# A change to a kernel

A Trainium2 kernel in Tile for eight cores. Each change is traced through the code before it is run; then its result is given, and at the end why.

## The inputs

From the reference program:

~~~python
kernel_name = 'mk_recurrent_d1_jaxref_r8_fec977'
~~~

The reference program's inputs, by name, type and shape, before any split over the cores:

~~~text
L0_attn_x: bfloat16 [1, 2048, 128]
L0_attn_Wq: bfloat16 [128, 128]
L0_attn_Wk: bfloat16 [128, 128]
L0_attn_Wv: bfloat16 [128, 128]
L0_attn_Wo: bfloat16 [128, 128]
L0_attn_gamma: bfloat16 [128]
L0_attn_beta: bfloat16 [128]
L0_ffn_ln1_w: bfloat16 [128]
L0_ffn_ln2_w: bfloat16 [128]
L0_ffn_Wq: bfloat16 [128, 128]
L0_ffn_bq: bfloat16 [128]
L0_ffn_Wk: bfloat16 [128, 32]
L0_ffn_bk: bfloat16 [32]
L0_ffn_Wv: bfloat16 [128, 32]
L0_ffn_bv: bfloat16 [32]
L0_ffn_qn_w: bfloat16 [8]
L0_ffn_kn_w: bfloat16 [8]
L0_ffn_Wg: bfloat16 [8, 8]
L0_ffn_bg: bfloat16 [8]
L0_ffn_Wo: bfloat16 [128, 128]
L0_ffn_bo: bfloat16 [128]
L0_ffn_Wr: bfloat16 [128, 8]
L0_ffn_br: bfloat16 [8]
L0_ffn_W1: bfloat16 [8, 128, 512]
L0_ffn_b1: bfloat16 [8, 512]
L0_ffn_W2: bfloat16 [8, 256, 128]
L0_ffn_b2: bfloat16 [8, 128]
~~~

## The kernel

This version passes the check below.

~~~python
import numpy as np
import ml_dtypes
import concourse.bass as bass
from concourse import mybir
from contextlib import ExitStack
F32 = mybir.dt.float32
BF16 = mybir.dt.bfloat16
I32 = mybir.dt.int32
U32 = mybir.dt.uint32
ALU = mybir.AluOpType
ACTF = mybir.ActivationFunctionType
AX = mybir.AxisListType
ET = mybir.EngineType
SC = float(1.0 / np.sqrt(8.0))
BIG = 3.0e38
GUARD = 60.0
VORD = [0, 1, 15, 2, 14, 3, 13, 4, 12, 5, 11, 6, 10, 7, 9, 8]
VPOS = {kt: i for i, kt in enumerate(VORD)}
NA = 4
def input_shard_spec():
    return {}
def _tables():
    p = np.arange(128)
    r = p % 32
    cm = np.zeros((128, 8), np.float32)
    cm[:, 0] = r // 8 == 0
    cm[:, 1] = r // 8 == 1
    cm[:, 2] = (r == 16) | (r == 17)
    iota8 = np.broadcast_to(np.arange(8, dtype=np.float32), (128, 8))
    bones = (p[:, None] // 8 == p[None, :] // 8).astype(np.float32) * (r[:, None] < 16)
    hm16 = (p[:, None] // 8 == np.arange(16)[None, :]).astype(np.float32)
    ident = np.eye(128, dtype=np.float32)
    cf = np.concatenate([cm, iota8, hm16, ident], 1).astype(np.float32)
    inv = 1.0 / 10000.0 ** (np.arange(0, 8, 2, dtype=np.float32) / 8)
    t = np.arange(2048, dtype=np.float32)
    fr = np.outer(t, inv.astype(np.float32)).astype(np.float32)
    cos, sin = np.cos(fr).astype(np.float32), np.sin(fr).astype(np.float32)
    cos8 = np.concatenate([cos, cos], 1)
    sin8 = np.concatenate([-sin, sin], 1)
    rep = (p[None, :] % 8 == np.arange(8)[:, None]).astype(np.float32)
    pc = np.zeros((8, 128, 84), np.float32)
    for c in range(8):
        for e in range(2):
            tt = 8 * (128 * e + p) + c
            pc[c, :, 8 * e : 8 * e + 8] = cos8[tt]
            pc[c, :, 16 + 8 * e : 24 + 8 * e] = sin8[tt]
            tt = 256 * c + 128 * e + p
            pc[c, :, 48 + 8 * e : 56 + 8 * e] = cos8[tt]
            pc[c, :, 64 + 8 * e : 72 + 8 * e] = sin8[tt]
        pc[c, :, 80] = c
        pc[c, :, 32:48] = p[:, None] <= 8 * np.arange(16)[None, :] + c
    return cf, ident, rep, pc, bones
def _pack(units):
    full = [b for u in units for b in u if b["w"] * b["U"] == 512]
    half = [b for u in units for b in u if b["w"] * b["U"] == 256]
    ch = []
    rest = {0: 0, 1: 4, 2: 2}[len(full) % 3]
    while len(full) > rest:
        ch.append(full[:3])
        full = full[3:]
    if not full and len(half) == 4 and len(ch) > 15:
        full = ch.pop(-2) + ch.pop()
        ch += [full[:2] + half[:1], full[2:4] + half[1:2], full[4:5] + half[2:3], full[5:] + half[3:]]
        full, half = [], []
    while full:
        ch.append(full[:2] + half[:1])
        full, half = full[2:], half[1:]
    while half:
        n = 3 if len(half) == 3 else 2
        ch.append(half[:n])
        half = half[n:]
    return ch
def _paired(nk, t0, q0, U):
    W = 16 * nk
    units = []
    for k in range(nk // 2 + 1):
        w = W if 2 * k < nk else W // 2
        pieces = [(t0 + k, q0 + 16 * k, W - 16 * k, 0, True)]
        if 0 < 2 * k < nk:
            pieces.append((t0 + nk - k, q0 + W - 16 * k, 16 * k, W - 16 * k, True))
        units.append([dict(u=(t0, k), g=g, U=U, w=w, pieces=pieces) for g in range(4)])
    return units
def seg_chunks(kind):
    if kind == "A":
        return _pack(_paired(16, 0, 0, 2))
    if kind == "F0":
        return _pack(_paired(8, 0, 0, 4))
    units = [[dict(u=(0, k), g=g, U=4, w=128, pieces=[(k, 128, 128, 0, False)]) for g in range(4)] for k in range(8)]
    return _pack(units + _paired(8, 8, 128, 4))
class _Streamed:
    def __init__(self, eng):
        self.eng, self.cols = eng, 0.0
    def matmul(self, out, lhsT, rhs, **kw):
        n = 1
        for d in out.shape[1:]:
            n *= int(d)
        self.cols += n * int(lhsT.shape[0]) / 128 * (0.25 if "tile_position" in kw else 1.0)
        return self.eng.matmul(out, lhsT, rhs, **kw)
    def transpose(self, out, in_, ident):
        self.cols += int(in_.shape[0])
        return self.eng.transpose(out, in_, ident)
def kernel(tc, ins, outs):
    nc = tc.nc
    out = outs[0]
    cf_np, id_np, rep_np, pc_np, bones_np = _tables()
    bf = ml_dtypes.bfloat16
    cf_d = nc.inline_tensor(cf_np, name="cf_tab")
    id_d = nc.inline_tensor(id_np.astype(bf), name="id_tab")
    rep_d = nc.inline_tensor(rep_np.astype(bf), name="rep_tab")
    bones_d = nc.inline_tensor(bones_np.astype(bf), name="bones_tab")
    pc_d = nc.inline_tensor(pc_np, name="pc_tab")
    I = lambda n: ins["L0_" + n]
    x2 = I("attn_x")[:, :, :].rearrange("o t d -> (o t) d")
    V, S, G, PE = nc.vector, nc.scalar, nc.gpsimd, _Streamed(nc.tensor)
    with ExitStack() as st:
        cp = st.enter_context(tc.sbuf_pool(name="cp", bufs=1))
        wp = st.enter_context(tc.sbuf_pool(name="wp", bufs=2))
        pp = st.enter_context(tc.sbuf_pool(name="pp", bufs=7))
        sp = st.enter_context(tc.psum_pool(name="sp", bufs=2))
        mp = st.enter_context(tc.psum_pool(name="mp", bufs=1))
        ap_ = st.enter_context(tc.psum_pool(name="accp", bufs=1))
        st.enter_context(tc.manual_schedule(engines={ET.PE, ET.Activation, ET.DVE, ET.Pool}))
        T = lambda shape, dt, name: cp.tile(shape, dt, name=name)
        pid = nc.sync.partition_id()
        xk = T([128, 2, 128], BF16, "xk")
        xc = x2.rearrange("(c e p) d -> c p e d", c=8, p=128)
        nc.sync.dma_start(out=xk[:], in_=xc[bass.ds(pid, 1)].rearrange("o p e d -> (o p) e d"))
        xl = T([128, 2, 128], BF16, "xl")
        x8 = x2.rearrange("(e p c) d -> c p e d", c=8, p=128)
        nc.sync.dma_start(out=xl[:], in_=x8[bass.ds(pid, 1)].rearrange("o p e d -> (o p) e d"))
        pc = T([128, 84], F32, "pc")
        nc.sync.dma_start(out=pc[:], in_=pc_d[bass.ds(pid, 1)].rearrange("o p f -> (o p) f"))
        def ld(q, shape, dt, name, src):
            t = T(shape, dt, name)
            q.dma_start(out=t[:], in_=src)
            return t
        idb = ld(S, [128, 128], BF16, "idb", id_d[:, :])
        wk_ = ld(S, [128, 128], BF16, "wk_", I("attn_Wk")[:, :])
        wq_ = ld(S, [128, 128], BF16, "wq_", I("attn_Wq")[:, :])
        cf = ld(S, [128, cf_np.shape[1]], F32, "cf", cf_d[:, :])
        S.preload_act_table_set("natural_log_exp_and_others")
        wf = T([128, 192], BF16, "wf")
        nc.sync.dma_start(out=wf[:, 0:128], in_=I("ffn_Wq")[:, :])
        nc.sync.dma_start(out=wf[:, 128:160], in_=I("ffn_Wk")[:, :])
        nc.sync.dma_start(out=wf[:, 160:192], in_=I("ffn_Wv")[:, :])
        wv_ = ld(nc.sync, [128, 128], BF16, "wv_", I("attn_Wv")[:, :])
        ln1 = ld(G, [128, 1], BF16, "ln1", I("ffn_ln1_w")[:].unsqueeze(1))
        bqkv = T([128, 192], BF16, "bqkv")
        G.dma_start(out=bqkv[:, 0:128], in_=I("ffn_bq")[:].partition_broadcast(128))
        G.dma_start(out=bqkv[:, 128:160], in_=I("ffn_bk")[:].partition_broadcast(128))
        G.dma_start(out=bqkv[:, 160:192], in_=I("ffn_bv")[:].partition_broadcast(128))
        qn = ld(nc.sync, [128, 8], BF16, "qn", I("ffn_qn_w")[:].partition_broadcast(128))
        kn = ld(nc.sync, [128, 8], BF16, "kn", I("ffn_kn_w")[:].partition_broadcast(128))
        bone, bm0, bm1 = cf[:, 2:3], cf[:, 0:1], cf[:, 1:2]
        iota8, hm16, idf = cf[:, 8:16], cf[:, 16:32], cf[:, 32:160]
        zb = T([128, 512], BF16, "zb")
        V.memset(zb[:], 0.0)
        eps = T([128, 3], F32, "eps")
        V.memset(eps[:, 0:1], 1e-5)
        V.memset(eps[:, 1:2], 1e-6)
        V.memset(eps[:, 2:3], 1e-11)
        eps5, eps6, eps11 = eps[:, 0:1], eps[:, 1:2], eps[:, 2:3]
        wkT = T([128, 2, 4, 32], BF16, "wkT")
        wqT = T([128, 2, 4, 32], BF16, "wqT")
        V.memset(wkT[:], 0.0)
        V.memset(wqT[:], 0.0)
        ktok = T([128, 2, 4, 32], BF16, "ktok")
        V.memset(ktok[:], 0.0)
        V.memset(ktok[:, :, :, 16:18], 1.0)
        VA = T([128, 16, 16, 9], BF16, "VA")
        VF = T([128, 16, 4, 9], BF16, "VF")
        V.memset(VA[:, :, :, 8:9], 1.0)
        qtok = T([128, 2, 4, 4, 32], BF16, "qtok")
        V.memset(qtok[:], 0.0)
        onesm = T([128, 128], BF16, "onesm")
        V.memset(onesm[:], 1.0 / 128)
        ones1 = T([1, 128], BF16, "ones1")
        V.memset(ones1[:], 1.0)
        class LN:
            def __init__(self, x, nm):
                self.x = x
                self.mv = T([128, 2, 2], F32, "mv" + nm)
                self.rs = T([128, 2], F32, "rs" + nm)
                self.r1 = T([128, 2], F32, "r1" + nm)
                self.o = T([128, 2, 128], BF16, "xn" + nm)
                self.st6 = T([128, 2, 6], F32, "st6" + nm)
                self.l5 = T([128, 2], F32, "l5" + nm)
                self.l6 = T([128, 2], F32, "l6" + nm)
            def stats(self):
                for e in range(2):
                    V.bn_stats(self.st6[:, e, :], self.x[:, e, :])
                for e in range(2):
                    V.bn_aggr(self.mv[:, e, :], self.st6[:, e, :])
            def rstd(self):
                S.activation(self.l5[:], self.mv[:, :, 1], ACTF.Ln, bias=eps5)
                S.activation(self.l6[:], self.mv[:, :, 1], ACTF.Ln, bias=eps11, scale=1.0 + 1e-6)
                S.activation(self.rs[:], self.l5[:], ACTF.Exp, scale=-0.5)
            def norm(self):
                for e in range(2):
                    V.tensor_scalar(
                        self.o[:, e, :], self.x[:, e, :], self.mv[:, e, 0:1], self.rs[:, e : e + 1],
                        ALU.subtract, ALU.mult,
                    )
                V.tensor_tensor(self.l5[:], self.l5[:], self.l6[:], ALU.subtract)
            def rms(self):
                S.activation(self.r1[:], self.l5[:], ACTF.Exp, scale=0.5)
        lk, lq = LN(xk, "k"), LN(xl, "q")
        mvl, rsl = lq.mv, lq.rs
        ps0 = sp.tile([128, 3, 512], F32, name="ps0", tag="s")
        ps1 = sp.tile([128, 3, 512], F32, name="ps1", tag="s")
        psF = mp.tile([128, 2, 192], F32, name="psF", tag="m")
        psKQ = ap_.tile([128, 512], F32, name="psKQ", tag="acc")
        def warm(n, o, fresh=True):
            for _ in range(n):
                PE.matmul(o, zb[:, 0:128], zb[:], start=fresh, stop=fresh, skip_group_check=not fresh)
        psK, psQ = ps0[:, 1, 0:256], ps0[:, 2, 0:256]
        wps = ps0[:, 0, :].bitcast(BF16)
        pt = ps1[:, 0, 0:256].bitcast(BF16)
        pwv = ps1[:, 2, 0:64].bitcast(BF16)
        xnTk = T([128, 256], BF16, "xnTk")
        xnTq = T([128, 256], BF16, "xnTq")
        K0L = T([128, 256], BF16, "K0L")
        K1L = T([128, 260], BF16, "K1L")
        QA = T([128, 2, 2, 256], BF16, "QA")
        wfs = T([128, 192], BF16, "wfs")
        wvT = T([128, 128], BF16, "wvT")
        qkv = T([128, 2, 192], F32, "qkv")
        kfl = T([128, 256], BF16, "kfl")
        mask = T([128, 16], BF16, "mask")
        qkw = T([128, 8], F32, "qkw")
        QF = T([128, 4, 256], BF16, "QF")
        xnG = T([128, 8, 256], BF16, "xnG")
        K0G = T([128, 8, 256], BF16, "K0G")
        K1G = T([128, 8, 260], BF16, "K1G")
        kfG = T([128, 8, 256], BF16, "kfG")
        ALLG = [list(range(8))]
        flat = lambda t, p: t[:, p].rearrange("c g x -> c (g x)")
        G.memset(K1L[:, 256:260], 0.0)
        warm(4, ps1[:, 1, :])
        PE.transpose(wps[:, 0:128], wk_[:], idb[:])
        PE.transpose(wps[:, 128:256], wq_[:], idb[:])
        S.copy(wkT[:, :, :, 0:16], wps[:, 0:128].rearrange("c (g p x) -> c p g x", g=4, p=2))
        S.copy(wqT[:, :, :, 0:16], wps[:, 128:256].rearrange("c (g p x) -> c p g x", g=4, p=2))
        warm(4, ps1[:, 1, :])
        lk.stats()
        lk.rstd()
        lq.stats()
        lq.rstd()
        lk.norm()
        lk.rms()
        for e in range(2):
            PE.transpose(pt[:, 128 * e : 128 * e + 128], lk.o[:, e, :], idb[:])
        V.tensor_copy(xnTk[:], pt[:, 0:256])
        PE.matmul(psK, flat(wkT, 0), xnTk[:], start=True, stop=True)
        lq.norm()
        lq.rms()
        V.tensor_scalar(K0L[:], psK, bone, None, ALU.add)
        for e in range(2):
            PE.transpose(pt[:, 256 + 128 * e : 384 + 128 * e], lq.o[:, e, :], idb[:])
        S.copy(xnTq[:], pt[:, 256:512])
        V.tensor_scalar(wfs[:], wf[:], ln1[:], None, ALU.mult)
        for e in range(2):
            PE.matmul(psF[:, e, 128:192], xnTk[:, 128 * e : 128 * e + 128], wfs[:, 128:192], start=True, stop=True)
        PE.matmul(psQ, flat(wqT, 0), xnTq[:], start=True, stop=True)
        S.activation(QA[:, 0, 0, :], psQ, ACTF.Copy, scale=bm0)
        S.activation(QA[:, 0, 1, :], psQ, ACTF.Copy, scale=bm1)
        exch = ExitStack()
        cc = exch.enter_context(
            tc.collective(replica_groups=ALLG, shared_outs=[xnG[:], K0G[:], kfG[:], K1G[:]], sems=4)
        )
        def gather(i, dst, src):
            cc.remote_dma_broadcast_einops(dst[:], src[:], remote_sem=cc.sems[i], repeat="R p f -> S p R f")
            cc.wait_inc(cc.sems[i], 16, acquire=[dst[:]])
        gather(0, K0G, K0L)
        gather(1, xnG, xnTk)
        for e in range(2):
            PE.matmul(psF[:, e, 0:128], xnTq[:, 128 * e : 128 * e + 128], wfs[:, 0:128], start=True, stop=True)
        PE.transpose(pwv, wv_[:], idb[:])
        S.copy(wvT[:].rearrange("p (h d) -> p h d", d=8), pwv.rearrange("p (d h) -> p h d", h=16))
        PE.matmul(psKQ[:, 0:256], flat(wkT, 1), xnTk[:], start=True, stop=True)
        PE.matmul(psKQ[:, 256:512], flat(wqT, 1), xnTq[:], start=True, stop=True)
        warm(3, ps1[:, 1, :])
        S.activation(K1L[:, 0:256], psKQ[:, 0:256], ACTF.Identity, bias=bone)
        S.activation(QA[:, 1, 0, :], psKQ[:, 256:512], ACTF.Copy, scale=bm0)
        S.activation(QA[:, 1, 1, :], psKQ[:, 256:512], ACTF.Copy, scale=bm1)
        def proj(r1, cols):
            for e in range(2):
                V.scalar_tensor_tensor(
                    qkv[:, e, cols], psF[:, e, cols], r1[:, e : e + 1], bqkv[:, cols], ALU.mult, ALU.add
                )
        class Rope:
            def __init__(self, lo, hi, co):
                H = (hi - lo) // 8
                self.n = n = 2 * H * 8
                self.t1 = T([128, n], F32, f"rt1{lo}")
                self.t2 = T([128, n], F32, f"rt2{lo}")
                self.ms = T([128, 2 * H], F32, f"ms{lo}")
                self.sv = qkv[:, :, lo:hi].rearrange("p e (h d) -> p e h d", d=8)
                self.v4 = lambda t: t[:].rearrange("p (e h d) -> p e h d", e=2, d=8)
                bc = lambda a: a.rearrange("p (e d) -> p e d", e=2).unsqueeze(2).to_broadcast([128, 2, H, 8])
                self.cb, self.sb = bc(pc[:, co : co + 16]), bc(pc[:, co + 16 : co + 32])
            def rot_a(self, eng):
                t1, t2, sv, sb = self.v4(self.t1), self.v4(self.t2), self.sv, self.sb
                eng.tensor_tensor(t2[:, :, :, 0:4], sv[:, :, :, 4:8], sb[:, :, :, 0:4], ALU.mult)
                eng.tensor_tensor(t2[:, :, :, 4:8], sv[:, :, :, 0:4], sb[:, :, :, 4:8], ALU.mult)
                V.tensor_tensor(t1, sv, self.cb, ALU.mult)
            def rot_b(self, w=None):
                V.tensor_tensor(self.t1[:], self.t1[:], self.t2[:], ALU.add)
                V.tensor_tensor(self.t2[:], self.t1[:], self.t1[:], ALU.mult)
                if w is not None:
                    t1f = self.t1[:].rearrange("p (a d) -> p a d", d=8)
                    G.tensor_tensor(t1f, t1f, w[:].unsqueeze(1).to_broadcast([128, self.n // 8, 8]), ALU.mult)
                V.tensor_reduce(self.ms[:], self.t2[:].rearrange("p (a d) -> p a d", d=8), AX.X, ALU.add)
            def rms(self):
                S.activation(self.ms[:], self.ms[:], ACTF.Ln, bias=eps6, scale=0.125)
                S.activation(self.ms[:], self.ms[:], ACTF.Exp, scale=-0.5)
                return self.v4(self.t1), self.ms[:].rearrange("p (e h) -> p e h", e=2)
        G.tensor_scalar(mask[:], pc[:, 32:48], BIG, None, ALU.mult)
        G.tensor_tensor(qkw[:], qn[:], kn[:], ALU.mult)
        rk, rq = Rope(128, 160, 48), Rope(0, 128, 0)
        proj(lk.r1, slice(128, 192))
        rk.rot_a(V)
        proj(lq.r1, slice(0, 128))
        rk.rot_b()
        k1, kms = rk.rms()
        V.tensor_copy(ktok[:, :, :, 8:16], qkv[:, :, 160:192].rearrange("p e (g d) -> p e g d", d=8))
        rq.rot_a(G)
        V.tensor_tensor(ktok[:, :, :, 0:8], k1, kms.unsqueeze(3).to_broadcast([128, 2, 4, 8]), ALU.mult)
        def q_tok():
            q1, qms = rq.v4(rq.t1), rq.ms[:].rearrange("p (e h) -> p e h", e=2)
            for e in range(2):
                V.tensor_tensor(
                    qtok[:, e, :, :, 0:8].rearrange("p j g d -> p g j d"),
                    q1[:, e].rearrange("p (g j) d -> p g j d", g=4),
                    qms[:, e].rearrange("p (g j) -> p g j", g=4).unsqueeze(3).to_broadcast([128, 4, 4, 8]),
                    ALU.mult,
                )
        def f_k():
            ps = mp.tile([128, 256], BF16, name="pkf", tag="m")
            for e in range(2):
                PE.transpose(ps[:, 128 * e : 128 * e + 128], ktok[:, e].rearrange("p g x -> p (g x)"), idb[:])
            V.tensor_copy(kfl[:], ps[:])
            gather(2, kfG, kfl)
        def f_q():
            ps = mp.tile([128, 4, 256], BF16, name="pqf", tag="m")
            for j in range(4):
                for e in range(2):
                    PE.transpose(ps[:, j, 128 * e : 128 * e + 128], qtok[:, e, j].rearrange("p g x -> p (g x)"), idb[:])
            V.tensor_copy(QF[:], ps[:])
        def f_v(half):
            ps = mp.tile([128, 8, 128], BF16, name="pvf", tag="m")
            for i in range(8):
                kt = 8 * half + i
                PE.transpose(ps[:, i, :], kfG[:, kt // 2, 128 * (kt % 2) : 128 * (kt % 2) + 128], idb[:])
            V.tensor_copy(
                VF[:, 8 * half : 8 * half + 8], ps[:].rearrange("p k (g x) -> p k g x", g=4)[:, :, :, 8:17]
            )
        def a_v(b, pool=mp, tag="m"):
            ps = pool.tile([128, 4, 128], F32, name="pva", tag=tag)
            for i in range(4):
                kt = VORD[4 * b + i]
                PE.matmul(ps[:, i, :], xnG[:, kt // 2, 128 * (kt % 2) : 128 * (kt % 2) + 128], wvT[:], start=True, stop=True)
            V.tensor_copy(VA[:, 4 * b : 4 * b + 4, :, 0:8], ps[:].rearrange("p k (h d) -> p k h d", d=8))
        col = lambda n, name: ld(nc.sync, [128, 1], BF16, name, I(n)[:].unsqueeze(1))
        bones = ld(nc.sync, [128, 128], BF16, "bones", bones_d[:, :])
        wo_ = ld(nc.sync, [128, 128], BF16, "wo_", I("attn_Wo")[:, :])
        gam = col("attn_gamma", "gam")
        bet = col("attn_beta", "bet")
        ln2 = col("ffn_ln2_w", "ln2")
        rep = ld(nc.sync, [8, 128], BF16, "rep", rep_d[:, :])
        wg9 = T([8, 9], BF16, "wg9")
        nc.sync.dma_start(out=wg9[:, 0:8], in_=I("ffn_Wg")[:, :])
        nc.sync.dma_start(out=wg9[:, 8:9], in_=I("ffn_bg")[:].unsqueeze(1))
        wof = ld(nc.sync, [128, 128], BF16, "wof", I("ffn_Wo")[:, :])
        wr = ld(nc.sync, [128, 8], BF16, "wr", I("ffn_Wr")[:, :])
        b1 = ld(nc.sync, [8, 512], BF16, "b1", I("ffn_b1")[:, :])
        b2 = ld(nc.sync, [8, 128], BF16, "b2", I("ffn_b2")[:, :])
        bo = ld(nc.sync, [128, 128], BF16, "bo", I("ffn_bo")[:].partition_broadcast(128))
        br = ld(nc.sync, [128, 8], BF16, "br", I("ffn_br")[:].partition_broadcast(128))
        w1 = T([128, 8, 512], BF16, "w1")
        w2 = T([128, 2, 8, 128], BF16, "w2")
        def big_loads():
            G.tensor_copy(w1[0:1, 0, 0:1], kfG[0:1, 7, 0:1])
            G.tensor_copy(w2[0:1, :, 0, 0], kfG[0:1, 7, 0:2])
            nc.sync.dma_start(out=w1[:], in_=I("ffn_W1")[:, :, :].rearrange("e d f -> d e f"))
            for c in range(2):
                nc.sync.dma_start(
                    out=w2[:, c], in_=I("ffn_W2")[:, 128 * c : 128 * c + 128, :].rearrange("e p d -> p e d")
                )
        woC = T([128, 128], BF16, "woC")
        bW = T([128, 128], F32, "bW")
        nbg = T([128, 1], F32, "nbg")
        bd = T([128, 16, 8], BF16, "bd")
        wrs = T([128, 8], F32, "wrs")
        xnb = T([128, 2, 128], F32, "xnb")
        betb = T([128, 128], BF16, "betb")
        def prep_a():
            ps = mp.tile([128, 128], BF16, name="pwo", tag="m")
            PE.transpose(ps[:], wo_[:], idb[:])
            woS = T([128, 128], BF16, "woS")
            woT = T([128, 128], BF16, "woT")
            V.tensor_scalar(woS[:], ps[:], gam[:], None, ALU.mult)
            V.tensor_copy(woT[:], ps[:])
            def more():
                ps2 = mp.tile([128, 2, 128], F32, name="pwc", tag="m")
                PE.matmul(ps2[:, 0, :], onesm[:], woS[:], start=True, stop=True)
                PE.matmul(ps2[:, 1, :], betb[:], woT[:], start=True, stop=True)
                V.tensor_tensor(woC[:], woS[:], ps2[:, 0, :], ALU.subtract)
                V.tensor_copy(bW[:], ps2[:, 1, :])
            return more
        def prep_f():
            pg = mp.tile([128, 9], F32, name="pg", tag="m")
            PE.matmul(pg[:], rep[:], wg9[:], start=True, stop=True)
            wgr = T([128, 9], F32, "wgr")
            V.tensor_copy(wgr[:], pg[:])
            V.tensor_scalar(nbg[:], wgr[:, 8:9], -1.0, None, ALU.mult)
            G.tensor_tensor(
                bd[:], wgr[:, 0:8].unsqueeze(1).to_broadcast([128, 16, 8]),
                hm16.unsqueeze(2).to_broadcast([128, 16, 8]), ALU.mult,
            )
            G.tensor_scalar(wrs[:], wr[:], ln2[:], None, ALU.mult)
            for e in range(2):
                G.tensor_scalar(xnb[:, e, :], xl[:, e, :], mvl[:, e, 0:1], rsl[:, e : e + 1], ALU.subtract, ALU.mult)
            G.tensor_tensor(xnb[:], xnb[:], bo[:].unsqueeze(1).to_broadcast([128, 2, 128]), ALU.add)
        OA = T([128, 2, 128], BF16, "OA")
        OF = T([128, 2, 128], F32, "OF")
        accA = T([128, 512], F32, "accA")
        chA, chF = seg_chunks("A"), [seg_chunks("F0"), seg_chunks("F1")]
        segs = [("A", 0, chA[:NA]), ("F", 0, chF[0]), ("F", 1, chF[1]), ("A", 0, chA[NA:]), ("A", 1, chA)]
        items = [(si, ch) for si, (_, _, chs) in enumerate(segs) for ch in chs]
        NI = len(items)
        seg0 = [sum(len(c) for _, _, c in segs[:i]) for i in range(len(segs) + 1)]
        Pt, pst = {}, {}
        def poff(ch, b):
            return sum(x["U"] * x["w"] for x in ch[:b])
        def scores(idx, lead=0):
            si, ch = items[idx]
            br_, p, _ = segs[si]
            if br_ == "A":
                kG, Q = (K0G if p == 0 else K1G), QA[:, p]
            else:
                kG, Q = kfG, QF[:]
            pst[idx] = ps = sp.tile([128, 3, 512], F32, name="ps", tag="s")
            warm(lead, ps[:, 0, :])
            todo = []
            for b, bk in enumerate(ch):
                rows = slice(32 * bk["g"], 32 * bk["g"] + 32)
                U, w = bk["U"], bk["w"]
                pv = ps[:, b, 0 : U * w].rearrange("p (u c) -> p u c", u=U)
                for i, (kt, q0, n, off, _) in enumerate(bk["pieces"]):
                    todo.append((i, pv[:, :, off : off + n], rows, kt, q0, n))
            for _, o, rows, kt, q0, n in sorted(todo, key=lambda x: x[0]):
                PE.matmul(
                    o, kG[rows, kt // 2, 128 * (kt % 2) : 128 * (kt % 2) + 128], Q[rows, :, q0 : q0 + n],
                    start=True, stop=True,
                )
        def expo(idx):
            si, ch = items[idx]
            ps = pst.pop(idx)
            Pt[idx] = P = pp.tile([128, 1536], BF16, name="P", tag="P")
            tot = poff(ch, len(ch))
            if all(bk["U"] * bk["w"] == 256 for bk in ch):
                iv, ov = ps[:, 0 : len(ch), 0:256], P[:, 0:tot].rearrange("p (b c) -> p b c", c=256)
            else:
                iv, ov = ps[:].rearrange("p b c -> p (b c)")[:, 0:tot], P[:, 0:tot]
            S.activation(ov, iv, ACTF.Exp, scale=SC)
        def masks(idx):
            ch = items[idx][1]
            P = Pt[idx]
            b0 = 0
            while b0 < len(ch):
                b1_ = b0
                while b1_ < len(ch) and ch[b1_]["u"] == ch[b0]["u"]:
                    b1_ += 1
                bk = ch[b0]
                nu = (b1_ - b0) * bk["U"]
                v = P[:, poff(ch, b0) : poff(ch, b1_)].rearrange("p (u c) -> p u c", c=bk["w"])
                for _, _, _, off, diag in bk["pieces"]:
                    if diag:
                        vv = v[:, :, off : off + 16]
                        V.tensor_tensor(
                            vv, vv, mask[:].unsqueeze(1).to_broadcast([128, nu, 16]), ALU.min
                        )
                b0 = b1_
        units = []
        for si, (_, _, chs) in enumerate(segs):
            by = {}
            for ci, ch in enumerate(chs):
                for b, bk in enumerate(ch):
                    by.setdefault(bk["u"], []).append((seg0[si] + ci, b))
            for k in sorted(by, key=lambda x: max(by[x])):
                units.append((max(t[0] for t in by[k]), si, by[k]))
        acc_of = {}
        def av(ui):
            _, si, blocks = units[ui]
            br_, p, _ = segs[si]
            if si not in acc_of:
                acc_of[si] = ap_.tile([128, 512], F32, name="acc", tag="acc")
                PE.matmul(acc_of[si][:], zb[:, 0:128], zb[:], start=True, stop=False, skip_group_check=True)
            a2 = acc_of[si][:].rearrange("p (u c) -> p u c", u=2 if br_ == "A" else 4)
            qb = 0 if br_ == "A" else 128 * p
            last = ui + 1 == len(units) or units[ui + 1][1] != si
            work = []
            for it, b in blocks:
                ch = items[it][1]
                bk = ch[b]
                g, U, w = bk["g"], bk["U"], bk["w"]
                o = poff(ch, b)
                pv = Pt[it][:, o : o + U * w].rearrange("p (u c) -> p u c", u=U)
                for i, (kt, q0, n, off, _) in enumerate(bk["pieces"]):
                    v = pv[:, :, off : off + n]
                    dst = a2[32 * g : 32 * g + 9, :, q0 - qb : q0 - qb + n]
                    if br_ == "F":
                        work.append((i, 0, dst, VF[:, kt, g, :], v, g))
                    else:
                        for u in range(2):
                            lhs = VA[:, VPOS[kt], 4 * g + 2 * p + u, :]
                            work.append((i, u, dst[:, u], lhs, v[:, u], g))
            work.sort(key=lambda x: (x[0], x[1]))
            for i, (_, _, o, l, r, g) in enumerate(work):
                PE.matmul(
                    o, l, r, start=False, stop=last and i == len(work) - 1,
                    skip_group_check=True, tile_position=(0, 32 * g),
                )
        def finish(si):
            br_, p, _ = segs[si]
            acc = acc_of[si]
            if si == 0:
                V.tensor_copy(accA[:], acc[:])
                return []
            dt_, idn = (F32, idf) if br_ == "F" else (BF16, idb[:])
            ot = wp.tile([128, 512], dt_, name="ot" + br_, tag="ot" + br_)
            if si == 3:
                V.tensor_tensor(ot[:], acc[:], accA[:], ALU.add)
            elif si == 4:
                S.copy(ot[:, 0:256], acc[:, 0:256])
                V.tensor_copy(ot[:, 256:512], acc[:, 256:512])
            else:
                V.tensor_copy(ot[:], acc[:])
            def trans(pool=mp, tag="m"):
                po = pool.tile([128, 4, 4, 32], dt_, name="po", tag=tag)
                for i in range(4):
                    PE.transpose(
                        po[:, i].rearrange("p g r -> p (g r)"), ot[:, 128 * i : 128 * i + 128], idn,
                    )
                rc = wp.tile([128, 4, 4], F32, name="rc", tag="rc")
                V.reciprocal(rc[:], po[:, :, :, 8])
                if br_ == "A":
                    Ov = OA[:].rearrange("p e (g j d) -> p e g j d", g=4, d=8)
                    for jj in range(2):
                        V.tensor_tensor(
                            Ov[:, :, :, 2 * p + jj, :], po[:, 2 * jj : 2 * jj + 2, :, 0:8],
                            rc[:, 2 * jj : 2 * jj + 2].unsqueeze(3).to_broadcast([128, 2, 4, 8]), ALU.mult,
                        )
                else:
                    V.tensor_tensor(
                        OF[:, p].rearrange("p (g j d) -> p j g d", g=4, d=8), po[:, :, :, 0:8],
                        rc[:].unsqueeze(3).to_broadcast([128, 4, 4, 8]), ALU.mult,
                    )
            return [trans]
        kn2 = T([128, 2], F32, "kn2")
        qn2 = T([128, 2], F32, "qn2")
        kmx = T([128, 2], F32, "kmx")
        sqk = T([128, 2, 256], BF16, "sqk")
        sqq = T([128, 2, 256], BF16, "sqq")
        flag = T([1, 1], I32, "flag")
        onec = T([128, 1], BF16, "onec")
        def guard_sqk():
            G.tensor_tensor(sqk[:, 0, :], K0L[:], K0L[:], ALU.mult)
            G.tensor_tensor(sqk[:, 1, :], K1L[:, 0:256], K1L[:, 0:256], ALU.mult)
        def guard_sqq():
            G.tensor_copy(betb[:], bet[:].to_broadcast([128, 128]))
            G.tensor_tensor(sqq[:], QA[:, :, 0, :], QA[:, :, 1, :], ALU.add)
            G.tensor_tensor(sqq[:], sqq[:], sqq[:], ALU.mult)
        def guard_k():
            ps = mp.tile([128, 2, 256], F32, name="pgk", tag="m")
            PE.matmul(ps[:].rearrange("p a b -> p (a b)"), bones[:], sqk[:].rearrange("p a b -> p (a b)"),
                      start=True, stop=True)
            V.tensor_reduce(kn2[:], ps[:], AX.X, ALU.max)
            V.tensor_copy(K1L[:, 256:258], kn2[:])
            gather(3, K1G, K1L)
            exch.close()
        def guard_q():
            ps = mp.tile([128, 2, 256], F32, name="pgq", tag="m")
            PE.matmul(ps[:].rearrange("p a b -> p (a b)"), bones[:], sqq[:].rearrange("p a b -> p (a b)"),
                      start=True, stop=True)
            V.tensor_reduce(qn2[:], ps[:], AX.X, ALU.max)
            G.memset(onec[:], 1.0)
        def guard_flag():
            V.tensor_reduce(kmx[:], K1G[:, :, 256:258].rearrange("p r c -> p c r"), AX.X, ALU.max)
            viol = T([128, 3], BF16, "viol")
            w2m = T([128, 8], F32, "w2m")
            V.tensor_tensor(w2m[:], qkw[:], qkw[:], ALU.mult)
            V.tensor_tensor(kmx[:], kmx[:], qn2[:], ALU.mult)
            wmx = T([128, 1], F32, "wmx")
            V.tensor_reduce(wmx[:], w2m[:], AX.X, ALU.max)
            V.tensor_scalar(viol[:, 0:2], kmx[:], 8.0 * GUARD * GUARD, None, ALU.is_gt)
            V.tensor_scalar(viol[:, 2:3], wmx[:], GUARD * GUARD / 8.0, None, ALU.is_gt)
            def total():
                ps = mp.tile([1, 4], F32, name="pfl", tag="m")
                PE.matmul(ps[:, 0:3], onec[:], viol[:], start=True, stop=True)
                fl = T([1, 1], F32, "fl")
                V.tensor_reduce(fl[:], ps[:, 0:3], AX.X, ALU.add)
                V.tensor_copy(flag[:], fl[:])
            return total
        def replay(c, ui):
            kidx = T([128, 1024], F32, "kidx")
            G.iota(kidx[:], [[1, 1024]], base=0, channel_multiplier=-8, allow_small_or_imprecise_dtypes=True)
            qidx = T([128, 256], F32, "qidx")
            G.iota(qidx[:], [[8, 256]], base=0, channel_multiplier=-1, allow_small_or_imprecise_dtypes=True)
            tcol = T([128, 16], F32, "tcol")
            G.iota(tcol[:], [[128, 16]], base=0, channel_multiplier=0, allow_small_or_imprecise_dtypes=True)
            V.tensor_scalar(tcol[:], tcol[:], pc[:, 80:81], None, ALU.subtract)
            mmk = T([128, 1024], BF16, "mmk")
            V.tensor_scalar(mmk[:], kidx[:], pc[:, 80:81], -1.0e30, ALU.is_gt, ALU.mult)
            KC = T([128, 4, 2048], BF16, "KC")
            QC = T([128, 8, 256], BF16, "QC")
            for i, kG in enumerate((K0G, K1G, kfG, kfG)):
                S.copy(KC[:, i, :].rearrange("p (r f) -> p r f", r=8), kG[:, :, 0:256])
            V.tensor_copy(QC[:, 0:4, :], QA[:].rearrange("p a b q -> p (a b) q"))
            V.tensor_copy(QC[:, 4:8, :], QF[:])
            mx = T([128, 2, 4, 4], F32, "mx")
            mt = T([128, 2, 4, 32], BF16, "mt")
            mh = T([128, 8], F32, "mh")
            V.memset(mx[:], -3.0e38)
            V.memset(mt[:], 0.0)
            Qi = T([128, 256], BF16, "Qi")
            Ki = T([128, 2048], BF16, "Ki")
            with tc.For_i(0, 8, 1) as it_:
                V.tensor_copy(Qi[:], QC[:, bass.ds(it_, 1), :].rearrange("p o f -> p (o f)"))
                S.copy(Ki[:], KC[:, bass.ds(it_ // 2, 1), :].rearrange("p o f -> p (o f)"))
                for e in range(2):
                    for g in range(4):
                        rows = slice(32 * g, 32 * g + 32)
                        for kb in range(2 * e + 2):
                            ps = mp.tile([128, 512], F32, name="pmx", tag="m")
                            diag = kb >= 2 * e
                            PE.matmul(
                                ps[:], Qi[rows, 128 * e : 128 * e + 128], Ki[rows, 512 * kb : 512 * kb + 512],
                                start=True, stop=not diag,
                            )
                            if diag:
                                PE.matmul(
                                    ps[:], idb[:], mmk[:, 512 * (kb - 2 * e) : 512 * (kb - 2 * e) + 512],
                                    start=False, stop=True,
                                )
                            V.tensor_reduce(mx[:, e, g, kb : kb + 1], ps[:], AX.X, ALU.max)
                V.tensor_reduce(mh[:], mx[:].rearrange("p e g k -> p (e g) k"), AX.X, ALU.max)
                m2 = mt[:].rearrange("p e g x -> p (e g) x")
                V.tensor_scalar(m2[:, :, 16], mh[:], -1.0, None, ALU.mult)
                V.scalar_tensor_tensor(m2[:, :, 17], mh[:], -1.0, m2[:, :, 16], ALU.mult, ALU.subtract)
                ps = mp.tile([128, 256], BF16, name="pmt", tag="m")
                for e in range(2):
                    PE.transpose(ps[:, 128 * e : 128 * e + 128], mt[:, e].rearrange("p g x -> p (g x)"), idb[:])
                V.tensor_tensor(QC[:, bass.ds(it_, 1), :].rearrange("p o f -> p (o f)"), Qi[:], ps[:], ALU.add)
            V.tensor_copy(QA[:].rearrange("p a b q -> p (a b) q"), QC[:, 0:4, :])
            V.tensor_copy(QF[:], QC[:, 4:8, :])
            acc = acc_of[1]
            VC = T([128, 16, 4, 2, 9], BF16, "VC")
            V.memset(VC[:], 0.0)
            for kt in sorted({pc_[0] for ch in segs[0][2] for bk in ch for pc_ in bk["pieces"]}):
                V.tensor_copy(
                    VC[:, kt], VA[:, VPOS[kt]].rearrange("p (g j u) x -> p g j u x", g=4, j=2)[:, :, 0]
                )
            Kt = T([128, 128], BF16, "Kt")
            Vt = T([128, 4, 2, 9], BF16, "Vt")
            tq = T([128, 1], F32, "tq")
            mk = T([128, 256], BF16, "mk")
            Pq = T([128, 512], BF16, "Pq")
            for br_ in "AF":
                nA = br_ == "A"
                nq, nu = (256, 2) if nA else (128, 4)
                PE.matmul(acc[:], zb[:, 0:128], zb[:], start=True, stop=False, skip_group_check=True)
                with tc.For_i(0, 16 if nA else 8, 1) as kt:
                    S.copy(Kt[:], KC[:, 0 if nA else 2, bass.ds(kt * 128, 128)])
                    if nA:
                        V.tensor_copy(Vt[:], VC[:, bass.ds(kt, 1)].rearrange("p o g u x -> p (o g) u x"))
                    else:
                        V.tensor_copy(Vt[:, :, 0, :], VF[:, bass.ds(kt, 1)].rearrange("p o g x -> p (o g) x"))
                    V.tensor_copy(tq[:], tcol[:, bass.ds(kt, 1)])
                    V.tensor_scalar(mk[:], qidx[:], tq[:], None, ALU.is_ge)
                    for g in range(4):
                        rows = slice(32 * g, 32 * g + 32)
                        ps = mp.tile([128, 512], F32, name="prq", tag="m")
                        PE.matmul(
                            ps[:].rearrange("p (u q) -> p u q", u=nu), Kt[rows, :],
                            QA[rows, 0, :, :] if nA else QF[rows, :, 0:128], start=True, stop=True,
                        )
                        S.activation(Pq[:], ps[:], ACTF.Exp, scale=SC)
                        pv = Pq[:].rearrange("p (u q) -> p u q", u=nu)
                        V.scalar_tensor_tensor(
                            pv, pv, BIG, mk[:, 0:nq].unsqueeze(1).to_broadcast([128, nu, nq]), ALU.min, ALU.mult
                        )
                        for u in range(2 if nA else 1):
                            sl = slice(256 * u, 256 * u + 256) if nA else slice(0, 512)
                            PE.matmul(
                                acc[32 * g : 32 * g + 9, sl], Vt[:, g, u, :], Pq[:, sl], start=False, stop=False,
                                skip_group_check=True, tile_position=(0, 32 * g),
                            )
                if nA:
                    V.tensor_copy(accA[:], acc[:])
            def bank(idx, b, out_ap):
                bk = items[idx][1][b]
                rows = slice(32 * bk["g"], 32 * bk["g"] + 32)
                pv = out_ap.rearrange("p (u c) -> p u c", u=bk["U"])
                for kt, q0, n, off, _ in bk["pieces"]:
                    PE.matmul(
                        pv[:, :, off : off + n], kfG[rows, kt // 2, 128 * (kt % 2) : 128 * (kt % 2) + 128],
                        QF[rows, :, q0 : q0 + n], start=True, stop=True,
                    )
            for idx in range(seg0[2], c + 2):
                ch = items[idx][1]
                for b, bk in enumerate(ch):
                    w = bk["U"] * bk["w"]
                    ps = mp.tile([128, 512], F32, name="prp", tag="m")
                    bank(idx, b, ps[:, 0:w])
                    S.activation(Pt[idx][:, poff(ch, b) : poff(ch, b) + w], ps[:, 0:w], ACTF.Exp, scale=SC)
                if idx <= c:
                    masks(idx)
            for idx in sorted(pst):
                for b, bk in enumerate(items[idx][1]):
                    bank(idx, b, pst[idx][:, b, 0 : bk["U"] * bk["w"]])
        def guard(c, ui):
            f = nc.values_load(flag[0:1, 0:1])
            with tc.If(f > 0):
                replay(c, ui)
        g_sb = T([128, 2, 128], F32, "g_sb")
        xb = T([128, 2, 128], F32, "xb")
        last = []
        def post(e):
            L = {}
            W = lambda shape, dt, name: wp.tile(shape, dt, name=name, tag=name)
            def gate_t():
                ps = mp.tile([128, 128], F32, name="pT", tag="m")
                PE.transpose(ps[:], OF[:, e, :], idf)
                L["oTb"] = oTb = W([128, 128], BF16, "oTb")
                L["oT"] = oT = W([128, 128], F32, "oT")
                V.tensor_copy(oTb[:], ps[:])
                V.tensor_copy(oT[:], ps[:])
            def gate():
                ps = mp.tile([128, 128], F32, name="pgt", tag="m")
                PE.matmul(ps[:], bd[:].rearrange("p h d -> p (h d)"), L["oTb"][:], start=True, stop=True)
                L["eg"] = eg = W([128, 128], F32, "eg")
                S.activation(eg[:], ps[:], ACTF.Exp, bias=nbg[:], scale=-1.0)
            def gate2():
                eg = L["eg"]
                V.tensor_scalar(eg[:], eg[:], 1.0, None, ALU.add)
                V.reciprocal(eg[:], eg[:])
                go = W([128, 128], F32, "go")
                V.tensor_tensor(go[:], L["oT"][:], eg[:], ALU.mult)
                L["gh"] = gh = W([128, 128], BF16, "gh")
                L["gl"] = gl = W([128, 128], BF16, "gl")
                V.tensor_copy(gh[:], go[:])
                V.tensor_tensor(gl[:], go[:], gh[:], ALU.subtract)
            def wo():
                ps = mp.tile([128, 128], F32, name="pw", tag="m")
                PE.matmul(ps[:], L["gh"][:], wof[:], start=True, stop=False)
                PE.matmul(ps[:], L["gl"][:], wof[:], start=False, stop=True)
                L["xr"] = xr = W([128, 128], F32, "xr")
                V.tensor_tensor(xr[:], ps[:], xnb[:, e, :], ALU.add)
                sq = W([128, 128], F32, "sq2")
                V.tensor_tensor(sq[:], xr[:], xr[:], ALU.mult)
                L["rs2"] = ms2 = W([128, 1], F32, "ms2")
                V.tensor_reduce(ms2[:], sq[:], AX.X, ALU.add)
            def wo2():
                ms2, xr = L["rs2"], L["xr"]
                S.activation(ms2[:], ms2[:], ACTF.Ln, bias=eps6, scale=1.0 / 128)
                S.activation(ms2[:], ms2[:], ACTF.Exp, scale=-0.5)
                L["h2b"] = h2b = W([128, 128], BF16, "h2b")
                G.tensor_scalar(h2b[:], xr[:], ms2[:], None, ALU.mult)
            def xr_t():
                ps = mp.tile([128, 128], F32, name="pxr", tag="m")
                PE.transpose(ps[:], L["xr"][:], idf)
                L["xrT"] = xrT = W([128, 128], F32, "xrT")
                V.tensor_copy(xrT[:], ps[:])
            def router():
                ps = mp.tile([128, 8], F32, name="plg", tag="m")
                PE.matmul(ps[:], L["xrT"][:], wrs[:], start=True, stop=True)
                lg = W([128, 8], F32, "lg")
                mx = W([128, 8], F32, "mx")
                mi = W([128, 8], U32, "mi")
                mf = W([128, 1], F32, "mf")
                L["oh"] = oh = W([128, 8], BF16, "oh")
                L["ohf"] = ohf = W([128, 8], F32, "ohf")
                V.scalar_tensor_tensor(lg[:], ps[:], L["rs2"][:], br[:], ALU.mult, ALU.add)
                V.max(mx[:], lg[:])
                V.max_index(mi[:], mx[:], lg[:])
                V.tensor_copy(mf[:], mi[:, 0:1])
                V.tensor_scalar(oh[:], iota8, mf[:], None, ALU.is_equal)
                V.tensor_scalar(ohf[:], iota8, mf[:], None, ALU.is_equal)
                L["D"] = D = W([128, 8, 128], BF16, "D")
                for ex in range(4):
                    V.tensor_scalar(D[:, ex, :], idb[:], ohf[:, ex : ex + 1], None, ALU.mult)
                G.tensor_tensor(
                    D[:, 4:8], idb[:].unsqueeze(1).to_broadcast([128, 4, 128]),
                    oh[:, 4:8].unsqueeze(2).to_broadcast([128, 4, 128]), ALU.mult,
                )
                L["hm"] = W([128, 8, 128], BF16, "hm")
            def oh_t():
                ps = mp.tile([8, 128], BF16, name="poh", tag="m")
                PE.transpose(ps[:], L["oh"][:], idb[:])
                L["ohT"] = ohT = W([8, 128], BF16, "ohT")
                V.tensor_copy(ohT[:], ps[:])
            def hm(h):
                def f():
                    ps = mp.tile([128, 512], F32, name="phm", tag="m")
                    PE.matmul(
                        ps[:], L["h2b"][:], L["D"][:, 4 * h : 4 * h + 4, :].rearrange("p a b -> p (a b)"),
                        start=True, stop=True,
                    )
                    V.tensor_scalar(
                        L["hm"][:, 4 * h : 4 * h + 4, :].rearrange("p a b -> p (a b)"), ps[:], ln2[:], None, ALU.mult
                    )
                return f
            def u(exs):
                def f():
                    if exs[0] == 0:
                        L["pu"] = mp.tile([128, 512], F32, name="pu", tag="m")
                        PE.matmul(L["pu"][:], L["ohT"][:], b1[:], start=True, stop=False)
                    ps = L["pu"]
                    for ex in exs:
                        PE.matmul(ps[:], L["hm"][:, ex, :], w1[:, ex, :], start=False, stop=ex == 7)
                    if exs[-1] == 7:
                        L["e2"] = e2 = W([128, 256], F32, "e2")
                        S.activation(e2[:], ps[:, 256:512], ACTF.Exp, scale=-1.0)
                return f
            def act2():
                e2 = L["e2"]
                V.tensor_scalar(e2[:], e2[:], 1.0, None, ALU.add)
                L["act"] = act = W([128, 256], BF16, "actt")
                V.reciprocal(e2[:, 0:128], e2[:, 0:128])
            def act3():
                e2 = L["e2"]
                V.reciprocal(e2[:, 128:256], e2[:, 128:256])
                V.tensor_tensor(L["act"][:], L["pu"][:, 0:256], e2[:], ALU.mult)
            def act_t():
                pb = mp.tile([128, 512], F32, name="pat", tag="m")
                ps = pb[:, 0:128].bitcast(BF16)
                for c in range(2):
                    PE.transpose(ps[:, 128 * c : 128 * c + 128], L["act"][:, 128 * c : 128 * c + 128], idb[:])
                PE.matmul(pb[:, 128:256], L["ohT"][:], b2[:], start=True, stop=True)
                L["aT"] = aT = W([128, 256], BF16, "aT")
                V.tensor_copy(aT[:], ps)
                V.tensor_tensor(L["xr"][:], pb[:, 128:256], L["xr"][:], ALU.add)
            def y(h, pool=mp, tag="m"):
                def f():
                    ps = pool.tile([128, 4, 128], F32, name="py", tag=tag)
                    for c in range(2):
                        PE.matmul(
                            ps[:].rearrange("p a b -> p (a b)"), L["aT"][:, 128 * c : 128 * c + 128],
                            w2[:, c, 4 * h : 4 * h + 4, :].rearrange("p a b -> p (a b)"), start=c == 0, stop=c == 1,
                        )
                    acc_ = [L["xr"]]
                    if h == 0:
                        L["yt"] = W([128, 128], F32, "yt")
                    acc_.append(L["yt"])
                    for i in range(4):
                        t, oh_ = acc_[i % 2], L["ohf"][:, 4 * h + i : 4 * h + i + 1]
                        if h == 0 and i == 1:
                            V.tensor_scalar(t[:], ps[:, i, :], oh_, None, ALU.mult)
                        else:
                            V.scalar_tensor_tensor(t[:], ps[:, i, :], oh_, t[:], ALU.mult, ALU.add)
                    if h == 1:
                        V.tensor_tensor(L["xr"][:], L["xr"][:], L["yt"][:], ALU.add)
                return f
            def silu1():
                S.activation(g_sb[:, e, :], L["xr"][:], ACTF.Exp, scale=-1.0)
            def silu2():
                z, g = L["xr"][:], g_sb[:, e, :]
                V.tensor_scalar(g, g, 1.0, None, ALU.add)
                V.reciprocal(g, g)
                V.tensor_tensor(g, z, g, ALU.mult)
                G.tensor_tensor(xb[:, e, :], g, bW[:], ALU.mult)
                G.tensor_tensor(xb[:, e, :], xb[:, e, :], xl[:, e, :], ALU.add)
            chain = [
                (2, gate_t), (3, gate), (4, gate2), (5, wo), (6, wo2), (6, xr_t), (7, router), (8, oh_t),
                (9, hm(0)), (10, hm(1)), (11, u([0, 1, 2])), (12, u([3, 4, 5])), (13, u([6, 7])),
                (14, act2), (15, act3), (16, act_t),
            ]
            if e == 0:
                return chain + [(16.5, y(0)), (17.5, y(1)), (19, silu1), (20.5, silu2)]
            last.append(L)
            return chain + [(17, y(0)), (18, y(1, sp, "s"))]
        br_of = lambda si: segs[si][0]
        every = [T([128, 8, 128], BF16, f"every{e}") for e in range(2)]
        final = ExitStack()
        fin = []
        def open_final():
            fin.append(
                final.enter_context(
                    tc.collective(replica_groups=ALLG, shared_outs=[every[0][:], every[1][:]], sems=2)
                )
            )
        fill = {}
        add = lambda c, *fs: fill.setdefault(c, []).extend(fs)
        more = []
        add(0, f_q, guard_sqq)
        add(1, guard_k)
        add(2, lambda: f_v(0))
        add(3, lambda: f_v(1), big_loads)
        add(4, guard_q)
        add(5, prep_f)
        add(6, lambda: more.append(prep_a()))
        add(7, lambda: more[0]())
        add(8, lambda: more.append(guard_flag()))
        add(9, lambda: more[1]())
        add(10, lambda: a_v(2))
        add(13, lambda: a_v(3))
        add(NA + 10, open_final)
        STREAM = 1600
        ui = 0
        lead = 2
        scores(0)
        scores(1)
        expo(0)
        guard_sqk()
        rq.rot_b(qkw)
        rq.rms()
        warm(2, mp.tile([128, 512], F32, name="wm", tag="m")[:])
        f_k()
        expo(1)
        warm(2, ap_.tile([128, 512], F32, name="wa", tag="acc")[:])
        a_v(0)
        a_v(1, ap_, "acc")
        q_tok()
        for c in range(NI + 1):
            PE.cols = 0.0 if lead == 0 else -512.0 * lead
            if c < NI:
                masks(c)
            if 0 < c < NI - 1:
                expo(c + 1)
            if c + 2 < NI:
                scores(c + 2, lead)
            if c < NI - 3:
                for f in fill.pop(c, []):
                    f()
            while ui < len(units) and units[ui][0] <= c - 1:
                av(ui)
                si = units[ui][1]
                ui += 1
                if ui < len(units) and units[ui][1] != si:
                    if si == 1:
                        guard(c, ui)
                    for f in finish(si):
                        add(38.5 if si == 3 else c + 1, lambda f=f: f(ap_, "acc"))
                    if br_of(si) == "F":
                        for d, f in post(segs[si][1]):
                            add(c + 1 + d, f)
            if c < NI:
                for k in (c, c + 0.5):
                    for f in fill.pop(k, []):
                        f()
            lead = max(0, int((STREAM - PE.cols + 511) // 512))
            if ui < len(units) and units[ui][1] in acc_of:
                warm(lead, acc_of[units[ui][1]][:], fresh=False)
                lead = 0
        assert not fill, sorted(fill)
        st6a = wp.tile([128, 2, 6], F32, name="st6a", tag="st6")
        mva = T([128, 2, 2], F32, "mva")
        rsa = T([128, 2], F32, "rsa")
        res = [T([128, 128], BF16, f"res{e}") for e in range(2)]
        cf_ = fin[0]
        OT = T([128, 2, 128], BF16, "OT")
        tg = T([128, 2, 128], F32, "tg")
        z, g1 = last[0]["xr"], g_sb[:, 1, :]
        trans = finish(len(segs) - 1)[0]
        S.activation(g1, z[:], ACTF.Exp, scale=-1.0)
        trans(sp, "s")
        pO = sp.tile([128, 3, 512], F32, name="pO", tag="s")
        pt = pO[:, 0, 0:128].bitcast(BF16).rearrange("p (e t) -> p e t", e=2)
        V.tensor_scalar(g1, g1, 1.0, None, ALU.add)
        for e in range(2):
            PE.transpose(pt[:, e, :], OA[:, e, :], idb[:])
            S.copy(OT[:, e, :], pt[:, e, :])
            PE.matmul(pO[:, 1 + e, 0:128], OT[:, e, :], woC[:], start=True, stop=True)
            V.bn_stats(st6a[:, e, :], OA[:, e, :])
            V.bn_aggr(mva[:, e, :], st6a[:, e, :])
        S.activation(rsa[:], mva[:, :, 1], ACTF.Ln, bias=eps5)
        S.activation(rsa[:], rsa[:], ACTF.Exp, scale=-0.5)
        V.reciprocal(g1, g1)
        V.scalar_tensor_tensor(tg[:, 0, :], pO[:, 1, 0:128], rsa[:, 0:1], g_sb[:, 0, :], ALU.mult, ALU.mult)
        V.tensor_tensor(res[0][:], tg[:, 0, :], xb[:, 0, :], ALU.add)
        t1 = tg[:, 1, :]
        V.scalar_tensor_tensor(t1, pO[:, 2, 0:128], rsa[:, 1:2], bW[:], ALU.mult, ALU.add)
        V.tensor_tensor(t1, t1, z[:], ALU.mult)
        V.tensor_tensor(t1, t1, g1, ALU.mult)
        V.tensor_tensor(res[1][:], t1, xl[:, 1, :], ALU.add)
        ov = out[:, :, :].rearrange("o (e p r) d -> e (o p) r d", e=2, p=128)
        for e in range(2):
            cf_.remote_dma_broadcast_einops(
                every[e][:], res[e][:], remote_sem=cf_.sems[e], repeat="R p f -> S p R f"
            )
        for e in range(2):
            cf_.wait_inc(cf_.sems[e], 16, acquire=[every[e][:]])
        final.close()
        for e in range(2):
            (nc.sync if e == 0 else nc.scalar).dma_start(out=ov[e], in_=every[e][:])
~~~

## The check

Each version is built for the chip and then run in the instruction-level simulator with its race detector on. The run must end, and the outputs must be finite and agree with the reference within bounds. A version can fail by a data race, a semaphore race, a deadlock, NaN or inf, wrong values, a read of memory that it has not written, or a refusal by the build. The simulator fills memory that was never written with NaN and refuses most reads of bytes that still belong to an earlier tile. Tile gives a tile its slot at its first write; tiles of one tag take their slots in the order in which the code first writes them, while other ready work may be reordered; a deadlock over slots is found when the kernel is built.

## Change 1, to the kernel above

~~~diff
--- before.py
+++ after.py
@@ -478,7 +478,7 @@
                 for _, _, _, off, diag in bk["pieces"]:
                     if diag:
                         vv = v[:, :, off : off + 16]
-                        V.tensor_tensor(
+                        (G if items[idx][0] >= 3 else V).tensor_tensor(
                             vv, vv, mask[:].unsqueeze(1).to_broadcast([128, nu, 16]), ALU.min
                         )
                 b0 = b1_
~~~

### Trace

1. The diff has one hunk, in `masks(idx)`. For `items[idx][0] >= 3` the in-place `ALU.min` moves from `V` to `G`. It touches the tag "P" tiles of `pp` (SBUF, bf16, bufs=7) and reads `mask` [128,16]. No shape, tile, PSUM bank or explicit semaphore changes.

2. Which trips change? For "A", `_paired(16,0,0,2)` gives units k=0..8 of four blocks: 32 full blocks (2*256) and 4 half (2*128). 32%3=2 leaves rest 2, so there are 10 chunks of three, one of 2 full + 1 half, and one of 3 half: 12. F0 has 16 full and 4 half: rest 4, so 4 + 2 + 1 = 7. F1 has 48 full and 4 half: 16 chunks, two popped and four added: 18. The segments are 4, 7, 18, 8, 12, so seg0 = 0, 4, 11, 29, 37, 49 and NI=49. Items 29..48 move to `G`; items 0..28 stay on `V`.

3. Are the operands legal on GpSimd? `vv` comes from `pp.tile([128, 1536], BF16...)`, in an `sbuf_pool`; `mask` is a `cp` tile. The Trainium skill's PSUM page bars GpSimd from PSUM, and neither operand is there. Scores in PSUM are read by `S.activation` in `expo`, not here.

4. Shapes by hand. At item 29 (A chunk 4) three full blocks have w=256, U=2. If they share a unit, nu=6 and `vv` is [128,6,16] with `mask` broadcast to match; where units differ, the inner while splits them. In a middle A chunk, a unit such as k=3 has pieces at off 0 (n=208) and off 208 (n=48), both at least 16 wide. At item 48 three half blocks of k=8 have w=128, nu=6, one piece at off 0 with n=128. All slices stay inside `poff`. A stride-0 broadcast input on `G` already occurs in `D[:, 4:8]`. The Trainium skill does not list ALU ops per GpSimd instruction, so `min` keeps a small residue of doubt.

5. Does the min give the same values? The mask is `p <= 8*i+c` times BIG: 3e38 or 0, both finite. min(P,0)=0 at masked places, and min(P,3e38)=P for ordinary P. Operands are floats, and no integer path is involved. A large or infinite exponential is capped just as before.

6. Who orders the write against `expo` and `av`? `S.activation(ov, iv, ACTF.Exp...)` writes P, `masks` rewrites it, and `av` reads it as `Pt[it]`. All go through a tile, so the scheduler tracks the RAW and WAW edges and emits waits for Pool as it did for DVE. `av` takes units with max item <= c-1, emitted after `masks(c-1)`. Item 48 is masked at c=48 and read at c=49, the extra trip of `range(NI + 1)`. The order holds.

7. Can Pool's own neighbours race? The GPSIMD page warns that consecutive Pool instructions do not synchronise the Q7 cores when one reads partitions another core wrote. `mask` is written by `G.tensor_scalar(mask[:], ...)`, and each mask op reads the same partitions it writes, without crossing them. Two pieces of one unit cover disjoint columns.

8. Can slot reuse overtake the new reader? Tag "P" is first written by ACT in the same order, at `expo(c+1)`. The tile's release depends on all accessors, now including Pool, so the eighth tile waits for that access too. No PSUM slot changes.

9. Can the Pool queue close a cycle? `open_final` is at c=14, before the first Pool mask at c=29. `post(1)` is added from c=29, with deadlines 30+d; its router `G` op falls at c=37, `wo2` at 36, between masks in code order. Each depends only on instructions earlier in the code (`oh`, `ms2`, `xr`), and each mask on its earlier `expo` and on `mask`, also written earlier. With every edge pointing backwards in the listed order, no wait forms a ring. The final waits come after all masks.

10. Does the replay branch change? `guard(c, ui)` fires when segment 1 ends: its last item is 10, so c=11. Replay runs idx 11..12 and calls `masks(11)`; both belong to segment 2, hence still `V`.

11. Does the shared DVE/GpSimd port matter? The SBUF page calls it an exclusive lock: one side waits, costing time but no data.

12. Weighing: no fault found. The riskiest access is Pool's in-place rewrite of P between ACT's exp and PE's read; it is closed by `units[ui][0] <= c - 1` together with tile tracking. The remainder of doubt is a builder refusal of `min` on Pool. Forecast: the version should pass, only slower or faster.

Verdict before the run: it passes the check (chance of passing: 88 in 100).

### Result

The version was refused by the build.

~~~text
AssertionError: tensor_tensor on nc.gpsimd: min with in0 dt.bfloat16, in1 dt.bfloat16 and out dt.bfloat16 has no Pool-engine datapath: with a floating-point out the Pool engine runs only pow, or add, subtract and mult on floating-point inputs (neuron-cc: NCC_IBIR766 "the Pool engine only supports pow/add/subtract/mult for float TensorTensor", or NCC_IXCG966 / NCC_IXCG083 when in0 is a 32- or 64-bit integer); use nc.vector.tensor_tensor
~~~

## Trying a fix

The message says that `tensor_tensor` on `nc.gpsimd` has no datapath for `min` with bfloat16 in0, in1 and out; with a floating-point out Pool runs only pow, or add, subtract and mult on floating-point inputs. Both `vv` and `mask` are BF16. The changed engine choice in `masks` sends items 29 to 48 to `G`, so the build refuses this call. The other printed `G.tensor_tensor` calls use only mult and add. A repair that masks segments 3 and 4 on Pool with mult must keep the cap: after `replay`, a score in the causal future may exceed the row maximum, its exponential may be infinite, and infinity times 0 is NaN. A `G.tensor_scalar` min with `BIG` first makes it finite; `pc[:, 32:48]` already holds the 0 or 1 factor. Earlier segments keep `V`.

~~~diff
--- before.py
+++ after.py
@@ -479,7 +479,13 @@
                     if diag:
                         vv = v[:, :, off : off + 16]
-                        (G if items[idx][0] >= 3 else V).tensor_tensor(
-                            vv, vv, mask[:].unsqueeze(1).to_broadcast([128, nu, 16]), ALU.min
-                        )
+                        if items[idx][0] >= 3:
+                            G.tensor_scalar(vv, vv, BIG, None, ALU.min)
+                            G.tensor_tensor(
+                                vv, vv, pc[:, 32:48].unsqueeze(1).to_broadcast([128, nu, 16]), ALU.mult
+                            )
+                        else:
+                            V.tensor_tensor(
+                                vv, vv, mask[:].unsqueeze(1).to_broadcast([128, nu, 16]), ALU.min
+                            )
                 b0 = b1_
         units = []
~~~

Float mult is among the operations the message allows, and the cap becomes a `tensor_scalar`, which the message does not restrict. Kept values are multiplied by exactly 1 and masked values become 0, as before. Both Pool instructions touch the same partitions, and the tile tracking orders them before `av`. No tile or slot is added. The main risk is a second refusal, of `min` in a Pool `tensor_scalar`; the mixed BF16 and F32 inputs are a smaller one. Chance of passing: 82 in 100.

The patched version passed the check.

The run confirms that the build accepts the float min as a Pool `tensor_scalar` and the mult with a BF16 and an F32 input, and that the outputs agree; the patched version was not run on a chip. The patch cures the fault and keeps items 29 to 48 on Pool, at the price of two Pool instructions for each former min. The printed code shows no other place to mend.

## Why change 1 failed

The deciding rule comes from the build's message: on Pool, the op of a `tensor_tensor` and the dtypes of its inputs and output decide whether a datapath exists. Memory, shape and order play no part in this refusal.

In the passing kernel the min stood on `V` for every item, and the Pool `tensor_tensor` calls used only `ALU.mult` or `ALU.add`.

The build refuses this version, so no program exists and nothing reaches a chip.

The trace in hindsight. Step 4 came to the open question and passed over it. It took `D[:, 4:8]` as precedent, but that call is `ALU.mult`; it shows that a broadcast input works on `G` and says nothing about min. The step left a "small residue of doubt", and step 12 named a refusal of `min` on Pool as the remaining risk, yet forecast a pass. Step 3 asked whether the operands were legal but tested only their memory, never the op with its dtype.

A tally of the printed `G.tensor_tensor` calls would have exposed the gap: all are mult or add on float tiles, and `rot_a(G)` gives mult too. A `tensor_tensor` min on `G` was therefore new, with no support in the code. The tally alone could not prove a refusal. The patched version shows that the refusal does not extend to every float min on Pool: the `tensor_scalar` form passed.

The counts in step 2 (12, 7 and 18 chunks, NI=49) recount correctly, as do the replay indices of step 10.

To carry over. When an elementwise instruction moves from VectorE to Pool, check the instruction and its ALU op together with the dtypes against what Pool runs: by this message a `tensor_tensor` with a floating-point output is limited there to pow, or to add, subtract and mult on floating-point inputs. A neighbouring Pool call with another op is no evidence for the new op.
